# A change to a kernel

A Trainium2 kernel in raw Bass for eight cores. Each change is traced through the code before it is run; then its result is given, and at the end why.

## The inputs

From the reference program:

~~~python
kernel_name = 'mk_seq_postln_d1_jaxref_1024_c0ec82'
~~~

The reference program's inputs, by name, type and shape, before any split over the cores:

~~~text
L0_attn_resid: float32 [8, 4096, 1024]
L0_attn_W_Q: float32 [1024, 16, 64]
L0_attn_W_K: float32 [1024, 8, 64]
L0_attn_W_V: float32 [1024, 8, 64]
L0_attn_W_out: float32 [64, 16, 1024]
L0_attn_b_out: float32 [1024]
L0_ffn_wqkv: float32 [2, 1024, 1536]
L0_ffn_q_scale: float32 [2, 64]
L0_ffn_k_scale: float32 [2, 64]
L0_ffn_wo: float32 [2, 512, 1024]
L0_ffn_ln_g: float32 [2, 1024]
L0_ffn_ln_b: float32 [2, 1024]
L0_ffn_w1: float32 [2, 1024, 5460]
L0_ffn_b1: float32 [2, 5460]
L0_ffn_w2: float32 [2, 2730, 1024]
L0_ffn_b2: float32 [2, 1024]
~~~

## The kernel

This version passes the check below. Parts that the changes do not touch are left out, as marked.

~~~python
import numpy as np
import ml_dtypes
from contextlib import ExitStack
import concourse.bass as bass
import concourse.mybir as mybir
from concourse.bass_utils import run_bass_kernel_spmd
F32 = mybir.dt.float32
BF16 = mybir.dt.bfloat16
AF = mybir.ActivationFunctionType
ALU = mybir.AluOpType
T = 4096
D = 1024
NC = 8
QB = 512
NQB = T // QB
EPS = 1e-5
XW = 4160
XO = 64
NJ = 22
JW = [128] * 21 + [42]
HID = 2730
DEBUG = False
class Count:
    def __init__(self, sem):
        self.sem = sem
        self.val = 0
def p1_step_parts(b, s):
    if s < 4 * b:
        return [(s, 0, 512, 0, None)]
    if s == 4 * b:
        return [(4 * b, 0, 512, 0, 0)]
    if s == 4 * b + 1:
        return [(4 * b + 1, 128, 384, 128, 128), (4 * b + 3, 384, 128, 0, 0)]
    return [(4 * b + 2, 256, 256, 256, 256)]
def p1_first_col(b, s):
    return 256 if s == 4 * b + 2 else 0
def p1_plan():
    steps, start = [], []
    for b in range(NQB):
        start.append(len(steps))
        for p in range(8):
            for s in range(4 * b + 3):
                steps.append((b, p, s))
    start.append(len(steps))
    parts = {}
    def put(it, unit, c0=0, c1=NC):
        parts.setdefault(it, []).append((unit, c0, c1))
    def spread(its, group):
        pieces = []
        for u in group:
            n = 1 if u[0] in ("AT", "CT") else NC
            pieces += [(u, c) for c in range(n)]
        for i, (u, c) in enumerate(pieces):
            it = its[(i * len(its)) // len(pieces)]
            if u[0] in ("AT", "CT"):
                put(it, u)
            elif it in parts and parts[it][-1][0] == u and parts[it][-1][2] == c:
                parts[it][-1] = (u, parts[it][-1][1], c + 1)
            else:
                put(it, u, c, c + 1)
    for b in range(NQB):
        nxt, bef = b + 1 < NQB, b >= 1
        n = 4 * b + 3
        K = [("K", b + 1, i) for i in range(4)] if nxt else []
        V = [("V", b + 1, i) for i in range(4)] if nxt else []
        AT = [("AT", b + 1, i) for i in range(4)] if nxt else []
        W = [("W", b - 1, i) for i in range(8)] if bef else []
        CT = [("CT", b - 1, i) for i in range(4)] if bef else []
        groups = [AT[0:2] + V[0:2] + AT[2:4], W[0:2], W[2:4] + CT[0:1], W[4:6] + CT[1:2],
                  W[6:8] + CT[2:3], K[0:2] + CT[3:4], K[2:4], V[2:4]]
        for p in range(8):
            i0 = start[b] + p * n + 2
            if b == 0 and p == 0:
                for i in range(2, 8):
                    put(i // 2 - 1, ("Q", 0, i))
            if p == 0 and bef:
                put(i0, ("Q", b, 7))
            elif p >= 1 and nxt:
                put(i0, ("Q", b + 1, p - 1))
            spread(range(i0 + 1, i0 + n) if n > 3 else range(i0, i0 + n), groups[p])
    for i in range(8):
        put(start[NQB] + 6 + i // 2, ("W", NQB - 1, i))
    for i in range(4):
        put(start[NQB] + 14 + i, ("CT", NQB - 1, i))
    return steps, start, parts
def p1_outer_attention(nc, dr, ident_bf, mk):
    ctx = ExitStack()
    en = ctx.enter_context
    sems = []
    def sem(n):
        sems.append(nc.alloc_semaphore(name="p1_" + n))
        return sems[-1]
    wq_s = en(nc.sbuf_tensor("a_wq", [128, NC, D], BF16))
    wk_s = en(nc.sbuf_tensor("a_wk", [128, NC, 512], BF16))
    wv_s = en(nc.sbuf_tensor("a_wv", [128, NC, 512], BF16))
    wo_s = en(nc.sbuf_tensor("a_wo", [128, NC, D], BF16))
    bo_s = en(nc.sbuf_tensor("a_bo", [128, D], F32))
    kt = en(nc.sbuf_tensor("a_kt", [128, 4, T], BF16))
    vt = en(nc.sbuf_tensor("a_vt", [128, T // 128, 4, 192], BF16))
    qt = en(nc.sbuf_tensor("a_qt", [128, 8, 512], BF16))
    xT = en(nc.sbuf_tensor("a_xT", [128, NC, 512], BF16))
    xin = en(nc.sbuf_tensor("a_xin", [128, 2, D], BF16))
    pt = en(nc.sbuf_tensor("a_pt", [128, 4, 2, 512], BF16))
    zc = en(nc.sbuf_tensor("a_zc", [128, 2, 512], F32))
    rd = en(nc.sbuf_tensor("a_rd", [128, 512], F32))
    zt = en(nc.sbuf_tensor("a_zt", [128, 2, 8, 512], BF16))
    y = en(nc.sbuf_tensor("a_y", [128, 4, D], F32))
    yb = en(nc.sbuf_tensor("a_yb", [128, 2, D], BF16))
    xs = en(nc.sbuf_tensor("a_xs", [128, NC, 256], BF16))
    st = en(nc.sbuf_tensor("a_st", [128, 4, 12], F32))
    mv = en(nc.sbuf_tensor("a_mv", [128, 4, 4], F32))
    ps_s = [en(nc.psum_tensor(f"a_pss{i}", [128, 2, 512], F32)) for i in range(2)]
    ps_z = [en(nc.psum_tensor(f"a_psz{i}", [128, 512], F32)) for i in range(2)]
    ps_f = [en(nc.psum_tensor(f"a_psf{i}", [128, 512], F32)) for i in range(2)]
    w_in = [sem(f"w_in{i}") for i in range(5)]
    bo_in = sem("bo_in")
    x_in = [sem(f"x_in{i}") for i in range(2)]
    xr_in = [sem(f"xr_in{i}") for i in range(4)]
    x1_out = [sem(f"x1_out{i}") for i in range(4)]
    xt_out = sem("xt_out")
    ones_set = sem("ones_set")
    res_set = sem("res_set")
    s_done = sem("s_done")
    e_done = sem("e_done")
    pv_done = sem("pv_done")
    z_copied = sem("z_copied")
    den_ln = sem("den_ln")
    den_inv = sem("den_inv")
    zt_done = sem("zt_done")
    f_done = sem("f_done")
    f_free = sem("f_free")
    y_var = sem("y_var")
    y_ln = sem("y_ln")
    y_rstd = sem("y_rstd")
    y_norm = sem("y_norm")
    yb_set = sem("yb_set")
    v_own = sem("v_own")
    steps, start, parts = p1_plan()
    NG = len(steps)
    last_it = max(max(parts), NG + 4)
    n_st = lambda b: 4 * b + 3
    pair_last = [start[b] + (p + 1) * n_st(b) - 1 for b in range(NQB) for p in range(8)]
    pv_at = {}
    for g, (b, p, s) in enumerate(steps):
        pv_at.setdefault(g + (3 if s == 0 else 2), []).append(g)
    first_units = ([("AT", 0, i) for i in range(4)] + [("K", 0, i) for i in range(4)]
                   + [("Q", 0, i) for i in range(2)] + [("V", 0, i) for i in range(4)])
    units = {it: [u for u, _c0, c1 in parts[it] if c1 == NC] for it in sorted(parts)}
    order = first_units + [u for it in sorted(units) for u in units[it]]
    unit_no = {u: i for i, u in enumerate(order)}
    w_tile_it = {}
    for it in units:
        for kind, b, i in units[it]:
            if kind == "W" and i % 2 == 1:
                w_tile_it[b, i // 2] = it
    def unit_done(kind, b, i):
        return unit_no[kind, b, i] + 1
    with nc.Block() as blk:
        @blk.gpsimd
        def _(g):
            def load_x(tile):
                if tile >= 2:
                    g.wait_ge(f_done, unit_done("AT", (tile - 2) // 4, (tile - 2) % 4))
                g.dma_start(xin[:, tile % 2, :], dr["resid"][tile * 128:(tile + 1) * 128, :]
                            ).then_inc(x_in[tile % 2], 16)
            def add_bias(b, i):
                g.wait_ge(xr_in[i], 16 * (b + 1))
                g.tensor_tensor(y[:, i, :], y[:, i, :], bo_s[:, :], ALU.add).then_inc(res_set, 1)
            g.memset(vt[:, :, :, 64:128], 1.0).then_inc(ones_set, 1)
            for tile in range(4):
                load_x(tile)
            g.dma_start(wk_s[:, :, :], dr["wk"]).then_inc(w_in[0], 16)
            g.dma_start(wq_s[:, :, 0:256], dr["wq"][:, :, 0:256]).then_inc(w_in[2], 16)
            g.dma_start(wv_s[:, :, :], dr["wv"]).then_inc(w_in[1], 16)
            g.dma_start(wq_s[:, :, 256:512], dr["wq"][:, :, 256:512]).then_inc(w_in[4], 16)
            g.dma_start(wq_s[:, :, 512:D], dr["wq"][:, :, 512:D]).then_inc(w_in[4], 16)
            load_x(4)
            load_x(5)
            for c in range(0, NC, 2):
                g.dma_start(wo_s[:, c:c + 2, :], dr["wo"][:, c:c + 2, :]).then_inc(w_in[3], 16)
            g.wait_ge(bo_in, 16)
            for b in range(NQB + 1):
                for tile in range(4 * b + 6, min(4 * b + 8, 4 * NQB)):
                    load_x(tile)
                if b >= 1:
                    for i in range(4):
                        add_bias(b - 1, i)
                for tile in range(4 * b + 8, min(4 * b + 10, 4 * NQB)):
                    load_x(tile)
        @blk.sync
        def _(sy):
            sy.dma_start(bo_s[:, :], dr["bout"]).then_inc(bo_in, 16)
            for i in range(4):
                sy.dma_start(y[:, i, :], dr["resid"][i * 128:(i + 1) * 128, :]
                             ).then_inc(xr_in[i], 16)
            def store_x1(b, i):
                t0 = (4 * b + i) * 128
                sy.wait_ge(y_norm, 4 * b + i + 1)
                sy.dma_start(dr["x1"][1 + t0:1 + t0 + 128, :], y[:, i, :]).then_inc(x1_out[i], 16)
            def store_xT(b, h):
                t0 = b * 512 + h * 256
                sy.wait_ge(f_free, unit_done("CT", b, 2 * h + 1))
                sy.dma_start(dr["xT1"][:, XO + t0:XO + t0 + 256]
                             .rearrange("(c p) j -> p c j", p=128), xs[:, :, :]
                             ).then_inc(xt_out, 16)
            for b in range(NQB):
                for i in range(3):
                    store_x1(b, i)
                store_xT(b, 0)
                store_x1(b, 3)
                for i in range(4):
                    if b + 1 < NQB:
                        t0 = (4 * (b + 1) + i) * 128
                        sy.wait_ge(x1_out[i], 16 * (b + 1))
                        sy.wait_ge(yb_set, 4 * b + i + 1)
                        sy.dma_start(y[:, i, :], dr["resid"][t0:t0 + 128, :]
                                     ).then_inc(xr_in[i], 16)
                store_xT(b, 1)
            for i in range(4):
                sy.wait_ge(x1_out[i], 16 * NQB)
            sy.wait_ge(xt_out, 32 * NQB)
        @blk.tensor
        def _(t):
            def wait_bank(n):
                if n >= 2:
                    t.wait_ge(f_free, n - 1)
            def unit(kind, b, i, c0=0, c1=NC):
                n = unit_no[kind, b, i]
                out = ps_f[n % 2]
                if c0 == 0:
                    wait_bank(n)
                if kind == "AT":
                    tile = 4 * b + i
                    t.wait_ge(x_in[tile % 2], 16 * (tile // 2 + 1))
                    for c in range(NC):
                        inst = t.transpose(out[:, :].bitcast(BF16)[:, c * 128:(c + 1) * 128],
                                           xin[:, tile % 2, c * 128:(c + 1) * 128],
                                           ident_bf[:, :])
                elif kind == "CT":
                    t.wait_ge(yb_set, 4 * b + i + 1)
                    for c in range(NC):
                        inst = t.transpose(out[:, :].bitcast(BF16)[:, c * 128:(c + 1) * 128],
                                           yb[:, i % 2, c * 128:(c + 1) * 128], ident_bf[:, :])
                elif kind == "K":
                    if c0 == 0:
                        t.wait_ge(w_in[0], 16)
                        t.wait_ge(f_free, unit_done("AT", b, 3))
                    for c in range(c0, c1):
                        inst = t.matmul(out[:, :], wk_s[:, c, i * 128:(i + 1) * 128], xT[:, c, :],
                                        start=(c == 0), stop=(c == NC - 1))
                elif kind == "V":
                    if c0 == 0:
                        t.wait_ge(w_in[1], 16)
                        t.wait_ge(f_free, unit_done("AT", b, i))
                    for c in range(c0, c1):
                        inst = t.matmul(out[:, :], xT[:, c, i * 128:(i + 1) * 128], wv_s[:, c, :],
                                        start=(c == 0), stop=(c == NC - 1))
                elif kind == "Q":
                    if c0 == 0:
                        t.wait_ge(w_in[2], 16)
                        if i >= 2:
                            t.wait_ge(w_in[4], 32)
                        t.wait_ge(f_free, unit_done("AT", b, 3))
                    for c in range(c0, c1):
                        inst = t.matmul(out[:, :], wq_s[:, c, i * 128:(i + 1) * 128], xT[:, c, :],
                                        start=(c == 0), stop=(c == NC - 1))
                else:
                    if c0 == 0:
                        t.wait_ge(w_in[3], 64)
                        t.wait_ge(zt_done, 16 * (b + 1))
                    tile, h = i // 2, i % 2
                    for c in range(c0, c1):
                        inst = t.matmul(out[:, :], zt[:, b % 2, c, tile * 128:(tile + 1) * 128],
                                        wo_s[:, c, h * 512:(h + 1) * 512],
                                        start=(c == 0), stop=(c == NC - 1))
                if c1 == NC:
                    inst.then_inc(f_done, 1)
            def scores(g):
                b, p, s = steps[g]
                if g >= 2:
                    t.wait_ge(e_done, g - 1)
                if s == 0:
                    t.wait_ge(f_free, unit_done("Q", b, p))
                    if p == 0:
                        t.wait_ge(f_free, unit_done("K", b, 3))
                parts = p1_step_parts(b, s)
                masked = [q for q in parts if q[4] is not None]
                for n, (k, q0, w, c0, _m) in enumerate(parts):
                    for h in range(2):
                        inst = t.matmul(ps_s[g % 2][:, h, c0:c0 + w],
                                        kt[h * 64:h * 64 + 64, p // 2, k * 128:(k + 1) * 128],
                                        qt[h * 64:h * 64 + 64, p, q0:q0 + w],
                                        start=(n == 0), stop=not masked, skip_group_check=True)
                for n, (_k, _q, _w, _c, m) in enumerate(masked):
                    for h in range(2):
                        inst = t.matmul(ps_s[g % 2][:, h, m:m + 128], ident_bf[:, :], mk[:, :],
                                        start=False, stop=(n == len(masked) - 1),
                                        skip_group_check=True)
                inst.then_inc(s_done, 1)
            def values(g):
                b, p, s = steps[g]
                pi = 8 * b + p
                t.wait_ge(e_done, g + 1)
                if s == 0:
                    t.wait_ge(ones_set, 1)
                    t.wait_ge(f_free, unit_done("V", b, 3))
                    if pi >= 1:
                        t.wait_ge(z_copied, 2 * pi)
                parts = p1_step_parts(b, s)
                for n, (k, q0, w, c0, _m) in enumerate(parts):
                    for h in range(2):
                        inst = t.matmul(ps_z[h][:, q0:q0 + w],
                                        vt[:, k, p // 2, h * 64:h * 64 + 128],
                                        pt[:, g % 4, h, c0:c0 + w],
                                        start=(s == 0 and n == 0),
                                        stop=(s == n_st(b) - 1), skip_group_check=True)
                inst.then_inc(pv_done, 1)
            for u in first_units:
                unit(*u)
            for it in range(last_it + 1):
                if it < NG:
                    scores(it)
                for u, c0, c1 in parts.get(it, []):
                    unit(*u, c0, c1)
                for g in pv_at.get(it, []):
                    values(g)
        @blk.scalar
        def _(s):
            def den(pi):
                s.wait_ge(z_copied, 2 * (pi + 1))
                if pi >= 1:
                    s.wait_ge(zt_done, 2 * pi)
                s.activation(rd[0:64, :], zc[64:128, 0, :], AF.Ln).then_inc(den_ln, 1)
                s.activation(rd[64:128, :], zc[0:64, 1, :], AF.Ln).then_inc(den_ln, 1)
                s.wait_ge(den_ln, 2 * (pi + 1))
                s.activation(rd[:, :], rd[:, :], AF.Exp, scale=-1.0).then_inc(den_inv, 1)
            def rstd(b, i):
                n = 4 * b + i
                s.wait_ge(y_var, n + 1)
                s.activation(mv[:, i, 2:3], mv[:, i, 2:3], AF.Ln).then_inc(y_ln, 1)
                s.wait_ge(y_ln, n + 1)
                s.activation(mv[:, i, 3:4], mv[:, i, 2:3], AF.Exp, scale=-0.5
                             ).then_inc(y_rstd, 1)
            for it in range(last_it + 4):
                if it < NG:
                    b, p, si = steps[it]
                    lo = p1_first_col(b, si)
                    s.wait_ge(s_done, it + 1)
                    if it >= 4:
                        s.wait_ge(pv_done, it - 3)
                    s.activation(pt[:, it % 4, :, lo:512], ps_s[it % 2][:, :, lo:512], AF.Exp,
                                 scale=0.125).then_inc(e_done, 1)
                for pi in range(8 * NQB):
                    if pair_last[pi] + 3 == it:
                        den(pi)
                for (b, i), at in w_tile_it.items():
                    if at + 1 == it:
                        rstd(b, i)
        @blk.vector
        def _(v):
            own = Count(v_own)
            def unit_out(kind, b, i):
                n = unit_no[kind, b, i]
                src = ps_f[n % 2]
                v.wait_ge(f_done, n + 1)
                if kind == "AT":
                    if i == 0 and b >= 1:
                        v.wait_ge(f_done, unit_done("Q", b - 1, 7))
                    v.tensor_copy(xT[:, :, i * 128:(i + 1) * 128],
                                  src[:, :].bitcast(BF16).rearrange("p (c j) -> p c j", c=NC)
                                  ).then_inc(f_free, 1)
                elif kind == "CT":
                    half = 2 * b + i // 2
                    if i % 2 == 0 and half >= 1:
                        v.wait_ge(xt_out, 16 * half)
                    v.tensor_copy(xs[:, :, (i % 2) * 128:(i % 2) * 128 + 128],
                                  src[:, :].bitcast(BF16).rearrange("p (c j) -> p c j", c=NC)
                                  ).then_inc(f_free, 1)
                elif kind == "K":
                    v.tensor_copy(kt[:, i, b * 512:(b + 1) * 512], src[:, :]).then_inc(f_free, 1)
                elif kind == "V":
                    v.tensor_copy(
                        bass.AP(vt, (4 * b + i) * 768,
                                [[(T // 128) * 768, 128], [192, 4], [128, 2], [1, 64]]),
                        src[:, :].rearrange("p (a e d) -> p a e d", a=4, e=2)
                    ).then_inc(f_free, 1)
                elif kind == "Q":
                    if b >= 1:
                        v.wait_ge(s_done, pair_last[8 * (b - 1) + i] + 1)
                    v.tensor_copy(qt[:, i, :], src[:, :]).then_inc(f_free, 1)
                else:
                    tile, h = i // 2, i % 2
                    v.wait_ge(res_set, 4 * b + tile + 1)
                    v.tensor_tensor(y[:, tile, h * 512:(h + 1) * 512], src[:, :],
                                    y[:, tile, h * 512:(h + 1) * 512], ALU.add
                                    ).then_inc(f_free, 1)
                    v.wait_ge(f_free, n + 1)
                    v.bn_stats(st[:, tile, h * 6:h * 6 + 6], y[:, tile, h * 512:(h + 1) * 512]
                               ).then_inc(v_own, 1)
                    own.val += 1
                    if h == 1:
                        v.wait_ge(v_own, own.val)
                        v.bn_aggr(mv[:, tile, 0:2], st[:, tile, :]).then_inc(v_own, 1)
                        own.val += 1
                        v.wait_ge(v_own, own.val)
                        v.tensor_scalar(mv[:, tile, 2:3], mv[:, tile, 1:2], EPS, None, ALU.add
                                        ).then_inc(y_var, 1)
            def z_copy(pi):
                v.wait_ge(pv_done, pair_last[pi] + 1)
                if pi >= 1:
                    v.wait_ge(zt_done, 2 * pi)
                for h in range(2):
                    v.tensor_copy(zc[:, h, :], ps_z[h][:, :]).then_inc(z_copied, 1)
            def z_scale(pi):
                b, p = pi // 8, pi % 8
                v.wait_ge(den_inv, pi + 1)
                if b >= 2:
                    v.wait_ge(f_done, unit_done("W", b - 2, 7))
                v.tensor_tensor(zt[0:64, b % 2, p, :], zc[0:64, 0, :], rd[0:64, :], ALU.mult
                                ).then_inc(zt_done, 1)
                v.tensor_tensor(zt[64:128, b % 2, p, :], zc[64:128, 1, :], rd[64:128, :], ALU.mult
                                ).then_inc(zt_done, 1)
            def normalize(b, i):
                n = 4 * b + i
                v.wait_ge(y_rstd, n + 1)
                v.tensor_scalar(y[:, i, :], y[:, i, :], mv[:, i, 0:1], mv[:, i, 3:4],
                                ALU.subtract, ALU.mult).then_inc(y_norm, 1)
                v.wait_ge(y_norm, n + 1)
                if n >= 2:
                    v.wait_ge(f_done, unit_done("CT", (n - 2) // 4, (n - 2) % 4))
                v.tensor_copy(yb[:, i % 2, :], y[:, i, :]).then_inc(yb_set, 1)
            for u in first_units:
                unit_out(*u)
            for it in range(last_it + 6):
                for pi in range(8 * NQB):
                    if min(pair_last[pi] + 5, (pair_last + [1 << 30])[pi + 1] + 2) == it:
                        z_scale(pi)
                for u in units.get(it, []):
                    unit_out(*u)
                for pi in range(8 * NQB):
                    if pair_last[pi] + 2 == it:
                        z_copy(pi)
                for (b, i), at in w_tile_it.items():
                    if at + 3 == it:
                        normalize(b, i)
    ctx.close()
    nc.clear_and_free_semaphores(sems)
    nc.all_engine_barrier()
def p2_step_parts(tb, s):
    if tb == 0:
        return [[(4, 0, 512, 0, 0)],
                [(5, 128, 384, 128, 0), (7, 384, 128, 0, 0)],
                [(6, 256, 256, 256, 0)]][s]
    return [[(4, 0, 512, 0, 0)],
            [(3, 0, 512, 384, 1)],
            [(5, 128, 384, 128, 0), (0, 0, 128, 0, 1)],
            [(7, 384, 128, 384, 0), (2, 0, 384, 256, 1)],
            [(6, 256, 256, 256, 0), (1, 0, 256, 128, 1)]][s]
def p2_column(tb, s, n, q0):
    return 0 if tb == 0 and s == 1 and n == 1 else q0
def p2_first_col(tb, s):
    return 256 if tb == 0 and s == 2 else 0
def p2_plan():
    steps, start = [], []
    for tb in range(NQB):
        start.append(len(steps))
        for p in range(4):
            for s in range(5 if tb else 3):
                steps.append((tb, p, s))
    start.append(len(steps))
    units = {}
    def new_block(tb):
        return ([("QK", tb, m) for m in range(8)] + [("V", tb, i) for i in range(4)]
                + [("SS", tb, 0)] + [("IB", tb, m) for m in (0, 4, 1, 5, 2, 6, 3, 7)])
    for tb in range(NQB):
        qk = [("QK", tb + 1, m) for m in range(8)] if tb + 1 < NQB else []
        rest = new_block(tb + 1)[8:] if tb + 1 < NQB else []
        wo = [("W", tb - 1, i) for i in range(8)] if tb else []
        if rest and wo:
            order = (qk + [rest[0], wo[0], rest[1], wo[1], rest[4], rest[2], wo[2], rest[3], wo[3]]
                     + [rest[5], wo[4], rest[6], wo[5], rest[7], wo[6], rest[8], wo[7]] + rest[9:])
        elif rest:
            order = qk + rest[:2] + [rest[4]] + rest[2:4] + rest[5:]
        else:
            order = wo
        weight = {"QK": 8, "V": 8, "SS": 8, "IB": 1, "W": 4}
        total = sum(weight[u[0]] for u in order)
        first = 5 if not rest else 0
        n, run = start[tb + 1] - start[tb] - first, 0
        for u in order:
            units.setdefault(start[tb] + first + (run * n) // total, []).append(u)
            run += weight[u[0]]
    for i in range(8):
        units.setdefault(start[NQB] + 5 + i // 2, []).append(("W", NQB - 1, i))
    return steps, start, units, new_block(0)
def p2_inner_attention(nc, dr, layer, x_in_d, xT_d, x_out_d, ident_bf, mk_i):
    ctx = ExitStack()
    en = ctx.enter_context
    L = str(layer)
    sems = []
    def sem(n):
        sems.append(nc.alloc_semaphore(name=f"p2{L}_{n}"))
        return sems[-1]
    sb = lambda n, shape, dt: en(nc.sbuf_tensor(f"b{L}_{n}", shape, dt))
    w_s = sb("w", [128, NC, 1536], BF16)
    wo_s = sb("wo", [128, 4, D], BF16)
    sc = sb("sc", [128, 4], F32)
    sel = sb("sel", [128, 8, 128], BF16)
    selb = sb("selb", [128, 8, 128], BF16)
    xs = sb("xs", [128, 2, NC, 512], BF16)
    qf = sb("qf", [128, 4, 512], F32)
    t1 = sb("t1", [128, 8, 512], F32)
    sh = sb("sh", [128, 2, 512], F32)
    sq = sb("sq", [128, 8, 512], BF16)
    ssr = sb("ssr", [16, 512], F32)
    inv = sb("inv", [128, 512], BF16)
    tabs = sb("tabs", [128, 2, 4, 512], F32)
    qt = sb("qt", [128, 2, 4, 512], BF16)
    kt = sb("kt", [128, 4, 3, 512], BF16)
    vt = sb("vt", [128, 12, 4, 192], BF16)
    pt = sb("pt", [128, 4, 2, 512], BF16)
    zc = sb("zc", [128, 2, 512], F32)
    rd = sb("rd", [128, 512], F32)
    zt = sb("zt", [128, 2, 4, 512], BF16)
    xr = sb("xr", [128, 4, D], F32)
    ps_s = [en(nc.psum_tensor(f"b{L}_pss{i}", [128, 2, 512], F32)) for i in range(2)]
    ps_z = [en(nc.psum_tensor(f"b{L}_psz{i}", [128, 512], F32)) for i in range(2)]
    ps_f = [en(nc.psum_tensor(f"b{L}_psf{i}", [128, 512], F32)) for i in range(2)]
    wq_in = sem("wq_in")
    wv_in = sem("wv_in")
    wo_in = sem("wo_in")
    con_in = sem("con_in")
    x_in = [sem(f"x_in{i}") for i in range(2)]
    tab_in = [sem(f"tab_in{i}") for i in range(2)]
    tab_set = sem("tab_set")
    xr_in = [sem(f"xr_in{i}") for i in range(4)]
    x_out = [sem(f"x_out{i}") for i in range(4)]
    ones_set = sem("ones_set")
    inv_zero = sem("inv_zero")
    s_done = sem("s_done")
    e_done = sem("e_done")
    pv_done = sem("pv_done")
    f_done = sem("f_done")
    qf_set = sem("qf_set")
    sq_set = sem("sq_set")
    f_out = sem("f_out")
    t1_set = sem("t1_set")
    sh_set = sem("sh_set")
    sh_sin = sem("sh_sin")
    rot_done = sem("rot_done")
# ... lines 551 to 555 left out
    zt_done = sem("zt_done")
    steps, start, units, first_units = p2_plan()
    NG = len(steps)
    last_it = max(max(units), NG + 4)
    n_st = lambda tb: 5 if tb else 3
    pair_last = [start[tb] + (p + 1) * n_st(tb) - 1 for tb in range(NQB) for p in range(4)]
    pv_at = {}
    for g, (tb, p, s) in enumerate(steps):
        pv_at.setdefault(g + 2, []).append(g)
    order = first_units + [u for it in sorted(units) for u in units[it]]
    unit_no = {u: i for i, u in enumerate(order)}
    qk_count = {u: i + 1 for i, u in enumerate(u for u in order if u[0] == "QK")}
    out_count = {u: i + 1 for i, u in enumerate(u for u in order if u[0] != "QK")}
    def out_of(kind, tb, i):
        return out_count[kind, tb, i]
    def unit_done(kind, tb, i):
        return unit_no[kind, tb, i] + 1
    with nc.Block() as blk:
        @blk.gpsimd
        def _(g):
            def fold(tb):
                g.wait_ge(tab_in[tb % 2], 16 * (tb // 2 + 1))
                for i in range(4):
                    g.tensor_scalar(tabs[:, tb % 2, i, :], tabs[:, tb % 2, i, :], sc[:, i:i + 1],
                                    None, ALU.mult).then_inc(tab_set, 1)
            def rotate(tb, m):
                n = 8 * tb + m
                side = 2 * (m // 4)
                g.wait_ge(tab_set, 4 * (tb + 1))
                g.wait_ge(sh_set, n + 1)
                g.tensor_tensor(sh[:, n % 2, :], sh[:, n % 2, :], tabs[:, tb % 2, side + 1, :],
                                ALU.mult).then_inc(sh_sin, 1)
                g.wait_ge(sh_sin, n + 1)
                g.wait_ge(t1_set, n + 1)
                g.tensor_tensor(t1[:, m, :], t1[:, m, :], sh[:, n % 2, :], ALU.add
                                ).then_inc(rot_done, 1)
            for c in range(0, NC, 2):
                g.dma_start(w_s[:, c:c + 2, 0:1024], dr["wqkv"][:, c:c + 2, 0:1024]
                            ).then_inc(wq_in, 16)
            for c in range(0, NC, 4):
                g.dma_start(w_s[:, c:c + 4, 1024:1536], dr["wqkv"][:, c:c + 4, 1024:1536]
                            ).then_inc(wv_in, 16)
            for c in range(0, 4, 2):
                g.dma_start(wo_s[:, c:c + 2, :], dr["wo_i"][:, c:c + 2, :]).then_inc(wo_in, 16)
            g.memset(vt[:, :, :, 64:128], 1.0).then_inc(ones_set, 1)
            g.wait_ge(con_in, 48)
            for tb in range(NQB):
                fold(tb)
                for m in range(8):
                    rotate(tb, m)
        @blk.sync
        def _(sy):
            def load_x(tb):
                if tb >= 2:
                    sy.wait_ge(f_done, max(unit_done("V", tb - 2, 3), unit_done("QK", tb - 2, 7)))
                c0 = XO + tb * 512
                sy.dma_start(xs[:, tb % 2, 0:4, :],
                             xT_d[0:512, c0:c0 + 512].rearrange("(c p) j -> p c j", p=128)
                             ).then_inc(x_in[tb % 2], 16)
                sy.dma_start(xs[:, tb % 2, 4:8, :],
                             xT_d[512:1024, c0 - 1:c0 + 511]
                             .rearrange("(c p) j -> p c j", p=128)).then_inc(x_in[tb % 2], 16)
            def load_tab(tb):
                if tb >= 2:
                    sy.wait_ge(rot_done, 8 * (tb - 1))
                sy.dma_start(tabs[:, tb % 2, :, :], dr["tabs"][:, :, tb * 512:(tb + 1) * 512]
                             ).then_inc(tab_in[tb % 2], 16)
            def load_res(tb, i):
                t0 = 1 + (4 * tb + i) * 128
                if tb >= 1:
                    sy.wait_ge(x_out[i], 16 * tb)
                sy.dma_start(xr[:, i, :], x_in_d[t0:t0 + 128, :]).then_inc(xr_in[i], 16)
            load_x(0)
            sy.dma_start(sc[:, :], dr["sc"]).then_inc(con_in, 16)
            sy.dma_start(sel[:, :, :], dr["sel"]).then_inc(con_in, 16)
            sy.dma_start(selb[:, :, :], dr["selb"]).then_inc(con_in, 16)
            load_tab(0)
            load_x(1)
            load_tab(1)
            for i in range(4):
                load_res(0, i)
            for tb in range(NQB):
                if tb >= 1:
                    for i in range(4):
                        t0 = 1 + (4 * (tb - 1) + i) * 128
                        sy.wait_ge(f_out, out_of("W", tb - 1, 2 * i + 1))
                        sy.dma_start(x_out_d[t0:t0 + 128, :], xr[:, i, :]).then_inc(x_out[i], 16)
                if tb + 2 < NQB:
                    load_x(tb + 2)
                    load_tab(tb + 2)
                if tb >= 1:
                    for i in range(4):
                        load_res(tb, i)
            for i in range(4):
                t0 = 1 + (4 * (NQB - 1) + i) * 128
                sy.wait_ge(f_out, out_of("W", NQB - 1, 2 * i + 1))
                sy.dma_start(x_out_d[t0:t0 + 128, :], xr[:, i, :]).then_inc(x_out[i], 16)
            for i in range(4):
                sy.wait_ge(x_out[i], 16 * NQB)
        @blk.tensor
        def _(t):
            def unit(kind, tb, i):
                n = unit_no[kind, tb, i]
                out = ps_f[n % 2]
                if n >= 2:
                    before = order[n - 2]
                    if before[0] == "QK":
                        t.wait_ge(qf_set, qk_count[before])
                    else:
                        t.wait_ge(f_out, out_count[before])
                if kind in ("QK", "V"):
                    t.wait_ge(x_in[tb % 2], 32 * (tb // 2 + 1))
                if kind == "QK":
                    t.wait_ge(wq_in, 64)
                    for c in range(NC):
                        inst = t.matmul(out[:, :], w_s[:, c, i * 128:(i + 1) * 128],
                                        xs[:, tb % 2, c, :], start=(c == 0), stop=(c == NC - 1))
                elif kind == "V":
                    t.wait_ge(wv_in, 32)
                    for c in range(NC):
                        inst = t.matmul(out[:, :], xs[:, tb % 2, c, i * 128:(i + 1) * 128],
                                        w_s[:, c, 1024:1536], start=(c == 0), stop=(c == NC - 1))
                elif kind == "SS":
                    t.wait_ge(con_in, 48)
                    for m in range(8):
                        t.wait_ge(sq_set, 8 * tb + m + 1)
                        inst = t.matmul(out[:, :], sel[:, m, :], sq[:, m, :],
                                        start=(m == 0), stop=(m == 7))
                elif kind == "IB":
                    t.wait_ge(inv_zero, 1)
                    t.wait_ge(inv_set, tb + 1)
                    inst = t.matmul(out[:, :], selb[:, i, :], inv[:, :], start=True, stop=True)
                else:
                    t.wait_ge(wo_in, 32)
                    t.wait_ge(zt_done, 8 * (tb + 1))
                    tile, h = i // 2, i % 2
                    for c in range(4):
                        inst = t.matmul(out[:, :], zt[:, tb % 2, c, tile * 128:(tile + 1) * 128],
                                        wo_s[:, c, h * 512:(h + 1) * 512],
                                        start=(c == 0), stop=(c == 3))
                inst.then_inc(f_done, 1)
            def key_tile(tb, k):
                return (tb * 4 + k - 4) % 12
            def scores(g):
                tb, p, s = steps[g]
                if g >= 2:
                    t.wait_ge(e_done, g - 1)
                if s == 0:
                    t.wait_ge(f_out, max(out_of("IB", tb, p), out_of("IB", tb, p + 4)))
                parts = p2_step_parts(tb, s)
                for n, (k, q0, w, _m, _a) in enumerate(parts):
                    slot, c0 = key_tile(tb, k), p2_column(tb, s, n, q0)
                    for h in range(2):
                        t.matmul(ps_s[g % 2][:, h, c0:c0 + w],
                                 kt[h * 64:h * 64 + 64, p, slot // 4,
                                    (slot % 4) * 128:(slot % 4) * 128 + 128],
                                 qt[h * 64:h * 64 + 64, tb % 2, p, q0:q0 + w],
                                 start=(n == 0), stop=False, skip_group_check=True)
                for n, (_k, q0, _w, m, a) in enumerate(parts):
                    for h in range(2):
                        inst = t.matmul(ps_s[g % 2][:, h, m:m + 128], ident_bf[:, :], mk_i[:, a, :],
                                        start=False, stop=(n == len(parts) - 1),
                                        skip_group_check=True)
                inst.then_inc(s_done, 1)
            def values(g):
                tb, p, s = steps[g]
                pi = 4 * tb + p
                t.wait_ge(e_done, g + 1)
                if s == 0:
                    t.wait_ge(ones_set, 1)
                    t.wait_ge(f_out, out_of("V", tb, 3))
                    if pi >= 1:
                        t.wait_ge(z_copied, 2 * pi)
                for n, (k, q0, w, _m, _a) in enumerate(p2_step_parts(tb, s)):
                    c0 = p2_column(tb, s, n, q0)
                    for h in range(2):
                        inst = t.matmul(ps_z[h][:, q0:q0 + w],
                                        vt[:, key_tile(tb, k), p, h * 64:h * 64 + 128],
                                        pt[:, g % 4, h, c0:c0 + w], start=(s == 0 and n == 0),
                                        stop=(s == n_st(tb) - 1), skip_group_check=True)
                inst.then_inc(pv_done, 1)
            for u in first_units:
                unit(*u)
            for it in range(last_it + 1):
                if it < NG:
                    scores(it)
                for u in units.get(it, []):
                    unit(*u)
                for g in pv_at.get(it, []):
                    values(g)
        @blk.scalar
        def _(s):
# ... lines 748 to 761 left out
            def norm(tb):
# ... lines 763 to 768 left out
                s.activation(inv[0:16, :], ssr[:, :], AF.Exp, scale=-0.5).then_inc(inv_set, 1)
            def den(pi):
                s.wait_ge(z_copied, 2 * (pi + 1))
                if pi >= 1:
                    s.wait_ge(zt_done, 2 * pi)
                s.activation(rd[0:64, :], zc[64:128, 0, :], AF.Ln).then_inc(den_ln, 1)
                s.activation(rd[64:128, :], zc[0:64, 1, :], AF.Ln).then_inc(den_ln, 1)
                s.wait_ge(den_ln, 2 * (pi + 1))
                s.activation(rd[:, :], rd[:, :], AF.Exp, scale=-1.0).then_inc(den_inv, 1)
            for kind, tb, i in first_units:
                if kind == "QK":
                    take_qk(tb, i)
                elif kind == "SS":
                    norm(tb)
            for it in range(last_it + 4):
                if it < NG:
                    tb, p, si = steps[it]
                    lo = p2_first_col(tb, si)
# ... lines 787 to 789 left out
                    s.activation(pt[:, it % 4, :, lo:512], ps_s[it % 2][:, :, lo:512], AF.Exp,
                                 scale=8.0).then_inc(e_done, 1)
                for kind, tb, i in units.get(it - 1, []):
                    if kind == "SS":
                        norm(tb)
                for kind, tb, i in units.get(it, []):
                    if kind == "QK":
                        take_qk(tb, i)
                for pi in range(4 * NQB):
                    if pair_last[pi] + 3 == it:
                        den(pi)
        @blk.vector
        def _(v):
            def unit_out(kind, tb, i):
                n = unit_no[kind, tb, i]
                src = ps_f[n % 2]
                if kind == "QK":
                    k = 8 * tb + i
                    v.wait_ge(tab_set, 4 * (tb + 1))
                    v.wait_ge(qf_set, k + 1)
                    if tb >= 1:
                        v.wait_ge(f_out, out_of("IB", tb - 1, i))
                    v.tensor_tensor(t1[:, i, :], qf[:, k % 4, :], tabs[:, tb % 2, 2 * (i // 4), :],
                                    ALU.mult).then_inc(t1_set, 1)
                    if k >= 2:
                        v.wait_ge(rot_done, k - 1)
                    v.stream_shuffle(sh[:, k % 2, :], qf[:, k % 4, :],
                                     [(j + 16) % 32 for j in range(32)]).then_inc(sh_set, 1)
                    return
                v.wait_ge(f_done, n + 1)
                if kind == "V":
                    if tb >= 2:
                        v.wait_ge(pv_done, start[tb - 1])
                    v.tensor_copy(
                        bass.AP(vt, ((4 * tb + i) % 12) * 768,
                                [[12 * 768, 128], [192, 4], [128, 2], [1, 64]]),
                        src[:, :].rearrange("p (a e d) -> p a e d", a=4, e=2)
                    ).then_inc(f_out, 1)
                elif kind == "SS":
                    if tb >= 1:
                        v.wait_ge(inv_set, tb)
                    v.tensor_scalar(ssr[:, :], src[0:16, :], 1e-24, None, ALU.max
                                    ).then_inc(f_out, 1)
                elif kind == "IB":
                    v.wait_ge(rot_done, 8 * tb + i + 1)
                    if tb >= 2:
                        v.wait_ge(s_done, start[tb - 1])
                    dest = qt[:, tb % 2, i, :] if i < 4 else kt[:, i - 4, tb % 3, :]
                    v.tensor_tensor(dest, src[:, :], t1[:, i, :], ALU.mult).then_inc(f_out, 1)
                else:
                    tile, h = i // 2, i % 2
                    v.wait_ge(xr_in[tile], 16 * (tb + 1))
                    v.tensor_tensor(xr[:, tile, h * 512:(h + 1) * 512], src[:, :],
                                    xr[:, tile, h * 512:(h + 1) * 512], ALU.add
                                    ).then_inc(f_out, 1)
            def z_copy(pi):
                v.wait_ge(pv_done, pair_last[pi] + 1)
                if pi >= 1:
                    v.wait_ge(zt_done, 2 * pi)
                for h in range(2):
                    v.tensor_copy(zc[:, h, :], ps_z[h][:, :]).then_inc(z_copied, 1)
# ... lines 851 to 860 left out
            for u in first_units:
                unit_out(*u)
            for it in range(last_it + 4):
                for pi in range(4 * NQB):
                    if pair_last[pi] + 4 == it:
                        z_scale(pi)
                for u in units.get(it, []):
                    unit_out(*u)
                for pi in range(4 * NQB):
                    if pair_last[pi] + 2 == it:
                        z_copy(pi)
    ctx.close()
    nc.clear_and_free_semaphores(sems)
    nc.all_engine_barrier()
TB = 1024
NB = T // TB
NT = TB // 128
NW = 12
NH = 3
NY = 4
def p3_plan():
    order = []
    for q in range(NB):
        for j in range(NJ):
            for h in range(2):
                order += [("g", q, j, h), ("a", q, j, h)]
        for i in range(NT):
            for h in range(2):
                order.append(("y", q, i, h))
    return order
def p3_inner_ffn(nc, dr, layer, x_in_d, x_out_d, xT_out_d, x1_d, out_d, ident_bf):
    ctx = ExitStack()
    en = ctx.enter_context
    L = str(layer)
    final = out_d is not None
    sems = []
    def sem(n):
        sems.append(nc.alloc_semaphore(name=f"p3{L}_{n}"))
        return sems[-1]
    sb = lambda n, shape, dt: en(nc.sbuf_tensor(f"c{L}_{n}", shape, dt))
    w2_s = sb("w2", [128, NJ, D], BF16)
# ... lines 902 to 920 left out
    ps = [en(nc.psum_tensor(f"c{L}_ps{i}", [128, 512], F32)) for i in range(6)]
    ps_t = [en(nc.psum_tensor(f"c{L}_pst{i}", [128, 512], F32)) for i in range(2)]
# ... lines 923 to 965 left out
    def unit_done(*u):
        return unit_no[u] + 1
    with nc.Block() as blk:
        @blk.gpsimd
        def _(g):
            def load_w1(n):
                q, j, a = n // (2 * NJ), (n % (2 * NJ)) // 2, n % 2
                if n >= NW:
                    old = n - NW
                    g.wait_ge(m_done, unit_done("ga"[old % 2], old // (2 * NJ),
                                                (old % (2 * NJ)) // 2, 1))
                g.dma_start(w1_s[:, n % NW, :, :], dr["w1"][2 * j + a, :, :, :]
                            ).then_inc(w1_in[n % NW], 16)
            def add_bias(n):
                g.wait_ge(y_in[n % NY], 16 * (n // NY + 1))
                if final:
                    g.tensor_tensor(y[:, n % NY, :], y[:, n % NY, :], b2r[:, :], ALU.add
                                    ).then_inc(y_part, 1)
                    g.wait_ge(y_part, n + 1)
                    g.wait_ge(x1_in[n % 2], 16 * (n // 2 + 1))
                    g.tensor_tensor(y[:, n % NY, :], y[:, n % NY, :], x1t[:, n % 2, :], ALU.add
                                    ).then_inc(y_bias, 1)
                else:
                    g.tensor_tensor(y[:, n % NY, :], y[:, n % NY, :], b2r[:, :], ALU.add
                                    ).then_inc(y_bias, 1)
            for n in range(NW):
                load_w1(n)
                g.dma_start(w2_s[:, n, :], dr["w2"][:, n, :]).then_inc(w2_in, 16)
            for n in range(NW, NJ):
                g.dma_start(w2_s[:, n, :], dr["w2"][:, n, :]).then_inc(w2_in, 16)
            g.wait_ge(con_in, 48)
            for q in range(NB):
                n0 = q * 2 * NJ + NW
                for n in range(n0, n0 + 2 * NJ):
                    if n - n0 == NJ:
                        add_bias(q * NT)
                        add_bias(q * NT + 1)
                    if n < NB * 2 * NJ:
                        load_w1(n)
                for i in range(2, NT):
                    add_bias(q * NT + i)
# ... lines 1007 to 1134 left out
            def rstd(n):
                s.wait_ge(h_var, n + 1)
                s.activation(hmv[:, n % 2, 2:3], hmv[:, n % 2, 2:3], AF.Ln).then_inc(h_ln, 1)
                s.wait_ge(h_ln, n + 1)
                s.activation(hmv[:, n % 2, 3:4], hmv[:, n % 2, 2:3], AF.Exp, scale=-0.5
                             ).then_inc(h_rstd, 1)
# ... lines 1141 to 1280 left out
STAGES = ("p1", "p20", "p30", "p21", "p31")
EXT = set()
def STAGE_IN():
    made = {"p1": ("x1", "xT1"), "p20": ("x2",), "p30": ("x3", "xT3"), "p21": ("x4",)}
    return {t: t.replace("T", "") for s, ts in made.items() if s not in STAGES for t in ts}
def build_program():
    nc = bass.Bass("TRN2", target_bir_lowering=False)
    def given(name, shape, dt=F32):
        return nc.dram_tensor(name, shape, dt, kind="ExternalInput").ap()
    def between(name, shape, dt, made, *used):
        wanted = [u for u in used if u in STAGES]
        if made not in STAGES and not wanted:
            return None
        if made in STAGES:
            kind = "Internal" if wanted else "ExternalOutput"
# ... lines 1296 to 1298 left out
        return nc.dram_tensor(name, shape, dt, kind=kind).ap()
# ... lines 1300 to 1324 left out
    with ExitStack() as ctx:
        en = ctx.enter_context
        ident_bf = en(nc.sbuf_tensor("ident_bf", [128, 128], BF16))
        mk_do = en(nc.sbuf_tensor("mk_do", [128, 128], BF16))
        mk_i = en(nc.sbuf_tensor("mk_i", [128, 2, 128], BF16))
        zcol = en(nc.sbuf_tensor("zcol", [128, XO], BF16))
        boot = en(nc.semaphore("boot"))
        row_out = en(nc.semaphore("row_out"))
        zero_set = en(nc.semaphore("zero_set"))
        with nc.Block() as blk:
            @blk.vector
            def _(v):
                v.memset(zcol[:, :], 0.0).then_inc(zero_set, 1)
            @blk.sync
            def _(sy):
                sy.dma_start(ident_bf[:, :], dr["ident"]).then_inc(boot, 16)
                sy.dma_start(mk_do[:, :], dr["mask_do"]).then_inc(boot, 16)
                sy.dma_start(mk_i[:, :, :], dr["mask_i"]).then_inc(boot, 16)
                sy.wait_ge(zero_set, 1)
                n_out = 0
                for x, made in ((dr["x2"], "p20"), (dr["x4"], "p21")):
                    if made in STAGES:
                        sy.dma_start(x[0:1, :].rearrange("a (p j) -> (a p) j", p=32),
                                     zcol[0:32, :].bitcast(F32)).then_inc(row_out, 16)
                        n_out += 16
                for xT, made in ((dr["xT1"], "p1"), (dr["xT3"], "p30")):
                    if made in STAGES:
                        for c in range(NC):
                            sy.dma_start(xT[c * 128:(c + 1) * 128, 0:XO], zcol[:, :]
                                         ).then_inc(row_out, 16)
                            n_out += 16
                sy.wait_ge(boot, 48)
                sy.wait_ge(row_out, n_out)
# ... lines 1358 to 1365 left out
        if "p31" in STAGES:
            p3_inner_ffn(nc, la[1], 1, dr["x4"], None, None, dr["x1"], out, ident_bf)
    return nc
def kernel(**inputs):
    f32 = lambda n: np.asarray(inputs[n], np.float32)
    resid_full = np.ascontiguousarray(f32("L0_attn_resid"))
    B = resid_full.shape[0]
    def chunks(a):
        return np.ascontiguousarray(a.reshape(NC, 128, -1).transpose(1, 0, 2))
    hperm = np.zeros(D, np.int64)
    for h in range(16):
# ... lines 1377 to 1390 left out
    tabs = np.stack([np.tile(a[:, dims].T, (2, 1)) for a in
# ... lines 1392 to 1412 left out
    for l in range(2):
# ... lines 1414 to 1419 left out
        shared[f"sc{l}"] = np.ascontiguousarray(np.stack(
            [np.tile(a, 2) for a in (qs[dims], qs[dims ^ 32], ks[dims], ks[dims ^ 32])], axis=1))
# ... lines 1422 to 1438 left out
    res = run_bass_kernel_spmd(nc, in_maps, core_ids=list(range(B)))
    return np.stack([np.asarray(r["out"], np.float32) for r in res.results], axis=0)
~~~

## The check

Each version is built for the chip and then run in the instruction-level simulator with its race detector on. The run must end, and the outputs must be finite and agree with the reference within bounds. A version can fail by a data race, a semaphore race, a deadlock, NaN or inf, wrong values, a read of memory that it has not written, or a refusal by the build. The simulator fills memory that was never written with NaN and refuses most reads of bytes that still belong to an earlier tile.

## Change 1, to the kernel above

~~~diff
--- before.py
+++ after.py
@@ -58,6 +58,8 @@
                 parts[it][-1] = (u, parts[it][-1][1], c + 1)
             else:
                 put(it, u, c, c + 1)
+    def handover(first):
+        return first + 2 + first % 2
     for b in range(NQB):
         nxt, bef = b + 1 < NQB, b >= 1
         n = 4 * b + 3
@@ -69,7 +71,7 @@
         groups = [AT[0:2] + V[0:2] + AT[2:4], W[0:2], W[2:4] + CT[0:1], W[4:6] + CT[1:2],
                   W[6:8] + CT[2:3], K[0:2] + CT[3:4], K[2:4], V[2:4]]
         for p in range(8):
-            i0 = start[b] + p * n + 2
+            i0, i1 = handover(start[b] + p * n), handover(start[b] + p * n + n)
             if b == 0 and p == 0:
                 for i in range(2, 8):
                     put(i // 2 - 1, ("Q", 0, i))
@@ -77,7 +79,7 @@
                 put(i0, ("Q", b, 7))
             elif p >= 1 and nxt:
                 put(i0, ("Q", b + 1, p - 1))
-            spread(range(i0 + 1, i0 + n) if n > 3 else range(i0, i0 + n), groups[p])
+            spread(range(i0 + 1, i1) if n > 3 else range(i0, i1), groups[p])
     for i in range(8):
         put(start[NQB] + 6 + i // 2, ("W", NQB - 1, i))
     for i in range(4):
@@ -140,6 +142,7 @@
     last_it = max(max(parts), NG + 4)
     n_st = lambda b: 4 * b + 3
     pair_last = [start[b] + (p + 1) * n_st(b) - 1 for b in range(NQB) for p in range(8)]
+    pair_round = [(at + 2) // 2 * 2 for at in pair_last]
     pv_at = {}
     for g, (b, p, s) in enumerate(steps):
         pv_at.setdefault(g + (3 if s == 0 else 2), []).append(g)
@@ -317,13 +320,15 @@
                 inst.then_inc(pv_done, 1)
             for u in first_units:
                 unit(*u)
-            for it in range(last_it + 1):
-                if it < NG:
+            for r in range(0, last_it + 2, 2):
+                for it in range(r, min(r + 2, NG)):
                     scores(it)
-                for u, c0, c1 in parts.get(it, []):
-                    unit(*u, c0, c1)
-                for g in pv_at.get(it, []):
-                    values(g)
+                for it in (r, r + 1):
+                    for u, c0, c1 in parts.get(it, []):
+                        unit(*u, c0, c1)
+                for it in (r, r + 1):
+                    for g in pv_at.get(it, []):
+                        values(g)
         @blk.scalar
         def _(s):
             def den(pi):
@@ -341,8 +346,8 @@
                 s.wait_ge(y_ln, n + 1)
                 s.activation(mv[:, i, 3:4], mv[:, i, 2:3], AF.Exp, scale=-0.5
                              ).then_inc(y_rstd, 1)
-            for it in range(last_it + 4):
-                if it < NG:
+            for r in range(0, last_it + 6, 2):
+                for it in range(r, min(r + 2, NG)):
                     b, p, si = steps[it]
                     lo = p1_first_col(b, si)
                     s.wait_ge(s_done, it + 1)
@@ -351,10 +356,10 @@
                     s.activation(pt[:, it % 4, :, lo:512], ps_s[it % 2][:, :, lo:512], AF.Exp,
                                  scale=0.125).then_inc(e_done, 1)
                 for pi in range(8 * NQB):
-                    if pair_last[pi] + 3 == it:
+                    if pair_round[pi] + 2 == r:
                         den(pi)
                 for (b, i), at in w_tile_it.items():
-                    if at + 1 == it:
+                    if at // 2 * 2 + 2 == r:
                         rstd(b, i)
         @blk.vector
         def _(v):
@@ -431,17 +436,18 @@
                 v.tensor_copy(yb[:, i % 2, :], y[:, i, :]).then_inc(yb_set, 1)
             for u in first_units:
                 unit_out(*u)
-            for it in range(last_it + 6):
+            for r in range(0, last_it + 8, 2):
                 for pi in range(8 * NQB):
-                    if min(pair_last[pi] + 5, (pair_last + [1 << 30])[pi + 1] + 2) == it:
+                    if min(pair_round[pi] + 4, (pair_round + [1 << 30])[pi + 1]) == r:
                         z_scale(pi)
-                for u in units.get(it, []):
-                    unit_out(*u)
+                for it in (r, r + 1):
+                    for u in units.get(it, []):
+                        unit_out(*u)
                 for pi in range(8 * NQB):
-                    if pair_last[pi] + 2 == it:
+                    if pair_round[pi] == r:
                         z_copy(pi)
                 for (b, i), at in w_tile_it.items():
-                    if at + 3 == it:
+                    if at // 2 * 2 + 4 == r:
                         normalize(b, i)
     ctx.close()
     nc.clear_and_free_semaphores(sems)
~~~

### Trace

1. The hunks in diff order.
   - `p1_plan` gains `handover(first) = first + 2 + first % 2`, which is always even.
   - `i0, i1` replace `start[b] + p * n + 2` and `i0 + n`, and `spread` runs up to `i1`. This moves projection units (Q, K, V, AT, CT, W) among iterations.
   - `pair_round = (at + 2) // 2 * 2` is a new list.
   - The tensor loop steps by two: scores of r and r+1, then units of both, then values of both. It touches `ps_s`, `ps_f`, `ps_z`, `f_done`, `s_done` and `pv_done`.
   - The scalar loop runs two exps per round, then `den` at `pair_round + 2`, then `rstd` at W's round + 2.
   - The vector loop runs `z_scale` at `min(pair_round[pi] + 4, pair_round[pi+1])`, then the units of both iterations, then `z_copy` at `pair_round`, then `normalize` at W's round + 4.
   - No operand, shape, buffer or semaphore is new. `pair_round` is built before the Block from `pair_last`.

2. Numbers for b = 0, where n = 3. `pair_last` is 2, 5, 8, 11, 14, 17, 20, 23. `pair_round` is 4, 6, 10, 12, 16, 18, 22, 24. The gaps alternate 2 and 4. For b ≥ 1, n is at least 7 and the gap is at least 6.

3. Do the first rounds run? Exp(it) waits `pv_done` for `it - 3`, that is, values(it-4).
   - Exp 4 needs values(0), placed at iteration 3, in tensor round 2.
   - Exp 5 needs values(1), also at 3.
   - Scores(r+1) needs exp(r-1), which is in scalar round r-2.
   - In round 2 the units are Q(0,6), Q(0,7), then AT and V pieces from `range(2, 6)`. Vector has no `z_scale` before round 6, so it drains `ps_f` freely. `z_copy(0)` is in vector round 4 and waits for values(2), at 4, in tensor round 4.
   
   These rounds proceed.

4. Which exps depend on values of their own round? For exp(r+1) the needed values is r-3. If that step has s == 0, `pv_at` puts it at g + 3 = r, so it is issued in tensor round r after both scores and after every unit of r and r+1. For b = 0, s == 0 at g = 3, 9, 15, 21, which gives r = 6, 12, 18, 24.

5. Where does `z_scale` sit in those rounds? Pair 0: min(8, 6) = 6. Pair 2: min(14, 12) = 12. Pair 4: min(20, 18) = 18. Pair 6: min(26, 24) = 24. In each, `den` is at `pair_round + 2`, the same r, and scalar issues it after exp(r) and exp(r+1). Vector issues `z_scale` before the round's `unit_out` calls. So in these four rounds vector drains no unit of round r until exp(r+1) has run, and that needs values(r-3), behind tensor's units of round r.

6. Can tensor finish its units of round r with vector held? `wait_bank(n)` requires `f_free >= n - 1`, so unit n needs unit n-2 drained. With all earlier units drained, two units of the round can be written and a third cannot start.
   - Round 6 (p = 1): `handover(3)` = 6, `handover(6)` = 8. The unit is Q(1,0); `groups[1]` holds only W, empty for b = 0. One unit, so values(3) is reached. Its wait `z_copied >= 2` is met by `z_copy(0)` in vector round 4. This round closes.
   - Round 12 (p = 3): `handover(9)` = 12, `handover(12)` = 14. The unit is Q(1,2); `groups[3]` is empty. It closes the same way.
   - Round 18 (p = 5): `handover(15)` = 18, `handover(18)` = 20. `put(i0, ("Q", b + 1, p - 1))` places Q(1,4) at 18. `groups[5]` is K(1,0) and K(1,1), and n = 3 selects `range(18, 20)`. There are 16 pieces over two iterations: K(1,0) wholly at 18, K(1,1) wholly at 19. That makes three units in one round.

7. Round 18 followed by hand. Let Q(1,4) be unit m, so K(1,0) is m+1 and K(1,1) is m+2. Vector has drained everything through m-1 in earlier rounds, so `f_free` = m.
   - Tensor issues scores 18 and 19, Q(1,4) and K(1,0). The AT(1,3) wait of K was met in the rounds of p = 0. K(1,1) then waits for `f_free >= m + 1`.
   - Vector at round 18 is in `z_scale(4)`. Its body is partly printed: `v.wait_ge(den_inv, pi + 1)`, here 5. `unit_out("Q", 1, 4)`, which would make `f_free` m+1, follows on the same queue.
   - Scalar in round 18 runs exp 18: `pv_done >= 15`, values 0 to 14, with values(14) at 16. That passes. Exp 19 waits for `pv_done >= 16`, which needs values(15). `den(4)`, the fifth increment of `den_inv`, is after it.
   - values(15): step 15 is pair 5, s = 0, so `pv_at` is 18. Tensor issues it after K(1,1).

8. Could another line release the cycle? Is `den(4)` perhaps issued in an earlier scalar round? `pair_round[4]` is 16, and 16 + 2 = 18 is the only match. Is `z_scale(4)` issued after the units? The vector loop prints it first. Is `pv_done` raised by anything but values? Only `inst.then_inc(pv_done, 1)`. Is `f_free` raised by another engine? All its increments are in vector's `unit_out`. The Trainium skill says each engine has its own instruction stream, so a wait at its head holds what follows, and vector and scalar queues are strict FIFO. The cycle stands: K(1,1) → `f_free` → `z_scale(4)` → `den(4)` → exp 19 → values(15) → K(1,1).

9. Did the single-iteration order avoid this? There `z_scale(4)` was at min(14 + 5, 17 + 2) = 19, and `den(4)` at 17, after exp 17, which needs values(13) at 15. Tensor's units of 18 could drain before that, so no such cycle formed.

10. Remaining places. Round 24 has the same shape: Q(1,6), V(1,2), V(1,3) from `range(24, 26)`, with values(21) behind them. For b ≥ 1, `z_scale` is at `pair_round + 4` and `den` in an earlier scalar round, so this form does not recur. As for buffer reuse, the waits on `z_copied`, `zt_done`, `e_done` and `pv_done` are unchanged, and no wait is removed.

11. Weighing. The cycle in round 18 depends only on program order and semaphore counts, so it holds on every schedule and precedes any output. No race or wrong value is found before it. The expected end is a hang in the first block of the first stage.

Verdict before the run: it deadlocks (chance of passing: 3 in 100).

### Result

The version deadlocked.

~~~text
DeadlockException: Deadlock detected!
simulate(): machine quiescent with 5 timeline(s) still parked — deadlock:
  Core 0: PE waits for DVE, DVE waits for ACT, ACT waits for PE.
  Core 0: PE is stuck at I-974 (EventSemaphore, just before kernel.py:252): p1_f_free (Sem130) is 30 and must be >= 31. DVE I-14651 (TensorCopy, kernel.py:395) would add 1, but comes 5 instructions after I-14646, where DVE is stuck; 225 more instructions would add to it.
  Core 0: DVE is stuck at I-14646 (EventSemaphore, just before kernel.py:424): p1_den_inv (Sem127) is 4 and must be >= 5. ACT I-10861 (Activation, kernel.py:341) would add 1, but comes 7 instructions after I-10854, where ACT is stuck; 59 more instructions would add to it.
  Core 0: ACT is stuck at I-10854 (EventSemaphore, just before kernel.py:356): p1_pv_done (Sem124) is 15 and must be >= 16. PE I-990 (Matmult, kernel.py:315) would add 1, but comes 16 instructions after I-974, where PE is stuck; 1072 more instructions would add to it.
  Core 0: PL is stuck at I-118 (EventSemaphore, just before kernel.py:167): p1_f_done (Sem129) is 32 and must be >= 41. PE I-984 (Matmult, kernel.py:252) would add 1, but comes 10 instructions after I-974, where PE is stuck; 223 more instructions would add to it.
  Core 0: SP is stuck at I-233 (EventSemaphore, just before kernel.py:202): p1_y_norm (Sem134) is 0 and must be >= 1. DVE I-14747 (TensorScalarPtr, kernel.py:431) would add 1, but comes 101 instructions after I-14646, where DVE is stuck; 31 more instructions would add to it.
~~~

## Trying a fix

Step 7 found this fault: PE at `p1_f_free` 30 of 31 is K(1,1), DVE at `p1_den_inv` 4 of 5 is `z_scale(4)`, ACT at `p1_pv_done` 15 of 16 is exp 19. Vector must drain a round's units before `z_scale`, yet scale before the next `z_copy`.

~~~diff
--- before.py
+++ after.py
@@ -438,10 +438,10 @@
                 unit_out(*u)
             for r in range(0, last_it + 8, 2):
+                for it in (r, r + 1):
+                    for u in units.get(it, []):
+                        unit_out(*u)
                 for pi in range(8 * NQB):
                     if min(pair_round[pi] + 4, (pair_round + [1 << 30])[pi + 1]) == r:
                         z_scale(pi)
-                for it in (r, r + 1):
-                    for u in units.get(it, []):
-                        unit_out(*u)
                 for pi in range(8 * NQB):
                     if pair_round[pi] == r:
~~~

Rounds 18 and 24 now drain all three units, so tensor reaches values(15) and values(21), and `den` can follow. The new risk is a W unit drained ahead of the `z_scale` it needs. The last `z_scale` of a block falls at the next start + 4, while its W units begin at start + 10, or start + 6 after the last block. `z_copy` still follows `z_scale`. A later hidden cycle is the remaining risk, and a small one. Chance of passing: 90 in 100.

The patched version deadlocked.

~~~text
DeadlockException: Deadlock detected!
simulate(): machine quiescent with 5 timeline(s) still parked — deadlock:
  Core 0: DVE waits for PE, PE waits for DVE.
  Core 0: DVE is stuck at I-15992 (EventSemaphore, just before kernel.py:381): p1_f_done (Sem129) is 243 and must be >= 244. PE I-10056 (Matmult, kernel.py:245) would add 1, but comes 8 instructions after I-10048, where PE is stuck; 12 more instructions would add to it.
  Core 0: PE is stuck at I-10048 (EventSemaphore, just before kernel.py:245): p1_yb_set (Sem135) is 27 and must be >= 28. DVE I-15998 (TensorCopy, kernel.py:436) would add 1, but comes 6 instructions after I-15992, where DVE is stuck; 4 more instructions would add to it.
[cut]
~~~

### A second try, on top of the first

The first fault is gone: PE now stops far later, in block 7, at a fault the old hang hid. `p1_yb_set` 27 of 28 is the wait of CT(6,3); `p1_f_done` 243 of 244 is DVE waiting to drain that same unit, the last before the twelve closing ones. Block 7 has no K, so `groups[5]` holds CT(6,3) alone, at 998 + 1 = 999. W(6,7) ends at 967 + (15 * 31) // 17 = 994, so `at // 2 * 2 + 4` puts `normalize(6, 3)` in round 998, behind the units of 998 and 999. The old `at + 3` gave 997. `normalize` must precede the round's units. Moving it in the round cures every tie and leaves the plan alone. The message is cut after PE.

~~~diff
--- before.py
+++ after.py
@@ -438,4 +438,7 @@
                 unit_out(*u)
             for r in range(0, last_it + 8, 2):
+                for (b, i), at in w_tile_it.items():
+                    if at // 2 * 2 + 4 == r:
+                        normalize(b, i)
                 for it in (r, r + 1):
                     for u in units.get(it, []):
@@ -447,7 +450,4 @@
                     if pair_round[pi] == r:
                         z_copy(pi)
-                for (b, i), at in w_tile_it.items():
-                    if at // 2 * 2 + 4 == r:
-                        normalize(b, i)
     ctx.close()
     nc.clear_and_free_semaphores(sems)
~~~

In round 998 vector now normalizes first, from `rstd` in scalar round 996, whose exps need only values through 993. That gives `yb_set` 28 and frees CT(6,3). The new risk is `normalize` holding units that its own waits need. Its CT(n-2) wait points to an earlier round, except for the last tiles, whose CT units tensor reaches with their banks already drained. The closing rounds and the later stages remain unproven by the earlier runs. Chance of passing: 92 in 100.

The patched version passed the check.

The passing run confirms that moving `z_scale` and `normalize` cures both cycles; it was not run on a chip. Rounds of two stay; each moved call now waits at another point of its round. The first move was run without the second, and deadlocked in block 7; the second was not run without the first. The second try's 997 is the old formula `at + 3` applied to the new plan: in the kernel before the change W(6,7) ended at 993, so `normalize(6, 3)` stood at 996, and CT(6,3) at 998. The first try's start + 10 is the round in which W units begin in block 1; in larger blocks they begin later. For the first fault "Vector must drain" is too strong: issuing `den(pi)` before the round's exps would also open the cycle. For the second, CT(6,3) could be placed later in `p1_plan`.

## Why change 1 failed

Two rules decide this, both from the code's program order and counts. The change broke the first by putting `den(4)` and `z_scale(4)` in one round with three projection units over two `ps_f` buffers. Before it, `den` came two iterations ahead of `z_scale`, and units were drained in between.

- A wait ahead of a round's drains must not depend on work that tensor issues behind a third unit of that round.
- A call that produces what a unit waits for must precede that unit's drain on the vector queue. Rounding `at + 3` up to `at // 2 * 2 + 4` let `normalize(6, 3)` share a round with CT(6,3), and the round issued units first. Before the change, with one iteration at a time, `normalize(6, 3)` stood at iteration 996, ahead of CT(6,3) at 998.

The Trainium skill says ScalarE and VectorE queues are strict FIFO and names unsatisfiable waits as a cause of hangs, so a chip would be expected to hang too (not run).

The trace in hindsight. The forecast before the change's run was right, and step 7 decided it.

Step 7 is false in "Its body is partly printed": `z_scale` of `p1_outer_attention` is printed in full, and the cut one belongs to `p2_inner_attention`. The wait it quotes is right.

The result confirms step 8's claim that no other line releases the cycle. The second cycle of step 10, in round 24 with Q(1,6), V(1,2) and V(1,3), recounts correctly but was never reached in the failing version. The patched version lacks it, because those units are drained before `z_scale(6)`.

Step 10 clears b ≥ 1 for the `z_scale` form alone. The trace never set `normalize` against the CT units, and so it missed the cycle in block 7, where a group without K units holds CT(6,3) alone and places it early. The forecast of the first try weighed `z_scale` against W and `z_copy`, and left the same pairing out.

To carry over. When a software-pipelined loop is regrouped into rounds of several iterations, follow the in-round order on each engine's queue at the shortest block, and also at the last block, where groups lose units. Count units per round against the PSUM buffers. Look for a wait whose producer sits behind a later wait of the same round, and recheck every offset that rounding has lengthened.
